# Moving the row and context loads onto the sync queue and prefetching them ahead of each batch trip

A Trainium2 kernel in raw Bass, reviewed for correctness before it was run.

## The reference

~~~python
import numpy as np
import jax
import jax.numpy as jnp
def _softmax(x, axis=-1):
    return jax.nn.softmax(x, axis=axis)
def _gelu(x):
    return jax.nn.gelu(x, approximate=True)
def _silu(x):
    return jax.nn.silu(x)
def _sigmoid(x):
    return jax.nn.sigmoid(x)
def _layernorm(x, axis=-1, eps=1e-05):
    m = jnp.mean(x, axis=axis, keepdims=True)
    v = jnp.var(x, axis=axis, keepdims=True)
    return (x - m) / jnp.sqrt(v + eps)
def _scatter_add(tgt, idx, src, axis=0):
    return tgt.at[idx].add(src)
def _segment_sum(src, seg, n):
    return jax.ops.segment_sum(src, seg, n)
kernel_name = 'mk_flamingo_gated_d2_seqx_r4_f915b0'
def setup_inputs(seed: int=0):
    np.random.seed(seed)
    _w = jnp.asarray
    def _rec_inputs():
        import jax
        import jax.numpy as jnp
        _rk = jax.random.key(seed)
        x = -0.0002928 + 1 * jax.random.normal(jax.random.fold_in(_rk, 1), (2, 1024, 256), jnp.float32)
        _lenS = 1024 - jax.random.randint(jax.random.fold_in(_rk, 7), (2,), 0, max(1, 1024 // 4) + 1, jnp.int32)
        _lenS2 = 77 - jax.random.randint(jax.random.fold_in(_rk, 8), (2,), 0, max(1, 77 // 4) + 1, jnp.int32)
        _ctx_1024P = jax.random.normal(jax.random.fold_in(_rk, 11), (2, 16, 256), jnp.float32)
        _ctx_1024c = jax.random.dirichlet(jax.random.fold_in(_rk, 511), 0.3 * jnp.ones((16,), jnp.float32), (2, 77))
        _ctx_1024t = jnp.einsum('bsk,bkd->bsd', _ctx_1024c, _ctx_1024P)
        _ctx_1024t = _ctx_1024t * jax.lax.rsqrt(jnp.mean(jnp.square(_ctx_1024t)) + 1e-12) * 0.953939
        ctx_1024 = 2.81802e-05 + 1.00001 * (_ctx_1024t + 0.3 * jax.random.normal(jax.random.fold_in(_rk, 611), (2, 77, 256), jnp.float32))
        _validS = jnp.arange(1024)[None, :] < _lenS[:, None]
        _validS2 = jnp.arange(77)[None, :] < _lenS2[:, None]
        _causal = jnp.tril(jnp.ones((1024, 1024), dtype=bool))
        mask_BxS2_bk0 = jnp.logical_not(jnp.broadcast_to(_validS2[:, :], (2, 77)))
        mask_1xSxS2_ff0 = jnp.where(jnp.ones((1, 1024, 77), dtype=bool), 0.0, -1000000000.0).astype(jnp.float32)
        _g = jax.random.normal(jax.random.fold_in(_rk, 9001), (2, 2), jnp.float32)
        _g = jnp.sign(_g) * jnp.maximum(jnp.abs(_g), 1.0) + (_g == 0) * 1.0
        g_xattn = _g[0]
        g_ffn = _g[1]
        return (x, ctx_1024, mask_BxS2_bk0, mask_1xSxS2_ff0, g_xattn, g_ffn)
    x, ctx_1024, mask_BxS2_bk0, mask_1xSxS2_ff0, g_xattn, g_ffn = _rec_inputs()
    def _L0_xattn_setup():
        import jax, jax.numpy as jnp
        import numpy as np
        NUM_HEADS, NUM_KV, HEAD_DIM, WIDTH = (4, 1, 64, 256)
        MASK_FILL = -2.3819763e+38
        def _apply_rope(x, positions, max_wavelength=10000.0):
            d = x.shape[-1]
            freq_exp = 2.0 / d * jnp.arange(d // 2, dtype=jnp.float32)
            timescale = max_wavelength ** freq_exp
            radians = positions[..., None].astype(jnp.float32) / timescale
            radians = radians[..., None, :]
            sin, cos = (jnp.sin(radians), jnp.cos(radians))
            x1, x2 = jnp.split(x, 2, axis=-1)
            out = jnp.concatenate([x1 * cos - x2 * sin, x2 * cos + x1 * sin], axis=-1)
            return out.astype(x.dtype)
        def _rmsnorm(x, scale):
            var = jnp.mean(jnp.square(x.astype(jnp.float32)), axis=-1, keepdims=True)
            normed = x * jax.lax.rsqrt(var + 1e-06)
            return (normed * (1 + scale)).astype(x.dtype)
        key = jax.random.key(seed)
        ks = jax.random.split(key, 7)
        B, T, S = (8, 128, 512)
        return {'x': jax.random.normal(ks[0], (B, T, WIDTH), jnp.float32), 'mem_seq': jax.random.normal(ks[1], (B, S, WIDTH), jnp.float32), 'mem_mask': jax.random.randint(ks[2], (B, S), 0, 2).astype(bool), 'rms_scale': jax.random.normal(ks[3], (WIDTH,), jnp.float32) * 0.02, 'q_w': jax.random.normal(ks[4], (NUM_HEADS, WIDTH, HEAD_DIM), jnp.float32) / np.sqrt(WIDTH), 'kv_w': jax.random.normal(ks[5], (2, NUM_KV, WIDTH, HEAD_DIM), jnp.float32) / np.sqrt(WIDTH), 'out_w': jax.random.normal(ks[6], (NUM_HEADS, HEAD_DIM, WIDTH), jnp.float32) / np.sqrt(NUM_HEADS * HEAD_DIM)}
    _L0_xattn_all = _L0_xattn_setup()
    _L0_xattn_in = {k: v for k, v in _L0_xattn_all.items() if k in ('rms_scale', 'q_w', 'kv_w', 'out_w')}
    del _L0_xattn_all
    def _L0_ffn_setup():
        import jax, jax.numpy as jnp
        import numpy as np
        N_EMBD = 256
        N_STATE = 1024
        key = jax.random.key(seed)
        k_x, k_w1, k_b1, k_w2, k_b2 = jax.random.split(key, 5)
        x = jax.random.normal(k_x, (4, 512, N_EMBD), dtype=jnp.float32)
        w1 = jax.random.normal(k_w1, (N_EMBD, N_STATE), dtype=jnp.float32) * (1.0 / np.sqrt(N_EMBD))
        b1 = jax.random.normal(k_b1, (N_STATE,), dtype=jnp.float32) * 0.02
        w2 = jax.random.normal(k_w2, (N_STATE, N_EMBD), dtype=jnp.float32) * (1.0 / np.sqrt(N_STATE))
        b2 = jax.random.normal(k_b2, (N_EMBD,), dtype=jnp.float32) * 0.02
        return {'x': x, 'w1': w1, 'b1': b1, 'w2': w2, 'b2': b2}
    _L0_ffn_all = _L0_ffn_setup()
    _L0_ffn_in = {k: v for k, v in _L0_ffn_all.items() if k in ('w1', 'b1', 'w2', 'b2')}
    del _L0_ffn_all
    def _L1_xattn_setup():
        import jax, jax.numpy as jnp
        import numpy as np
        B, S, D_IN, D_MODEL = (4, 512, 256, 256)
        key = jax.random.key(seed)
        ks = jax.random.split(key, 8)
        glorot = np.sqrt(6.0 / (D_IN + D_MODEL))
        inp = {'q': jax.random.normal(ks[0], (B, S, D_IN), dtype=jnp.float32), 'k': jax.random.normal(ks[1], (B, S, D_IN), dtype=jnp.float32), 'v': jax.random.normal(ks[2], (B, S, D_IN), dtype=jnp.float32), 'mask': jnp.zeros((1, S, S), dtype=jnp.float32), 'kernel_q': jax.random.uniform(ks[3], (1, 1, D_IN, D_MODEL), jnp.float32, -glorot, glorot), 'kernel_k': jax.random.uniform(ks[4], (1, 1, D_IN, D_MODEL), jnp.float32, -glorot, glorot), 'kernel_v': jax.random.uniform(ks[5], (1, 1, D_IN, D_MODEL), jnp.float32, -glorot, glorot), 'bias_q': 0.05 * jax.random.normal(ks[6], (D_MODEL,), dtype=jnp.float32), 'bias_k': 0.05 * jax.random.normal(ks[7], (D_MODEL,), dtype=jnp.float32), 'bias_v': 0.05 * jax.random.normal(jax.random.fold_in(key, 7), (D_MODEL,), dtype=jnp.float32)}
        return inp
    _L1_xattn_all = _L1_xattn_setup()
    _L1_xattn_in = {k: v for k, v in _L1_xattn_all.items() if k in ('kernel_q', 'kernel_k', 'kernel_v', 'bias_q', 'bias_k', 'bias_v')}
    del _L1_xattn_all
    def _L1_ffn_setup():
        import jax, jax.numpy as jnp
        import numpy as np
        D_MODEL, D_FF, NUM_EXPERTS, RANK, TOP_K = (256, 1024, 8, 16, 2)
        B, S = (8, 512)
        def _expert_ffn(h, wi_w, wo_w, A, Bm):
            inter = jnp.einsum('bsd,fd->bsf', h, wi_w)
            lora = jnp.einsum('bsr,fr->bsf', jnp.einsum('bsd,rd->bsr', h, A), Bm)
            inter = jax.nn.relu(inter + lora)
            return jnp.einsum('bsf,df->bsd', inter, wo_w)
        key = jax.random.key(seed)
        ks = jax.random.split(key, 8)
        hidden_states = jax.random.normal(ks[0], (B, S, D_MODEL), dtype=jnp.float32)
        wi_w = jax.random.normal(ks[1], (D_FF, D_MODEL), dtype=jnp.float32) * (1.0 / np.sqrt(D_MODEL))
        wo_w = jax.random.normal(ks[2], (D_MODEL, D_FF), dtype=jnp.float32) * (1.0 / np.sqrt(D_FF))
        lora_As = jax.random.uniform(ks[3], (NUM_EXPERTS, RANK, D_MODEL), dtype=jnp.float32, minval=-1.0, maxval=1.0) / np.sqrt(D_MODEL)
        lora_Bs = jax.random.normal(ks[4], (NUM_EXPERTS, D_FF, RANK), dtype=jnp.float32) * 0.02
        top_k_indices = jnp.arange(TOP_K, dtype=jnp.int32)
        top_k_values = jax.random.uniform(ks[5], (TOP_K,), dtype=jnp.float32)
        return {'hidden_states': hidden_states, 'wi_w': wi_w, 'wo_w': wo_w, 'lora_As': lora_As, 'lora_Bs': lora_Bs, 'top_k_indices': top_k_indices, 'top_k_values': top_k_values}
    _L1_ffn_all = _L1_ffn_setup()
    _L1_ffn_in = {k: v for k, v in _L1_ffn_all.items() if k in ('wi_w', 'wo_w', 'lora_As', 'lora_Bs', 'top_k_indices', 'top_k_values')}
    del _L1_ffn_all
    return {'x': x, 'ctx_1024': ctx_1024, 'mask_BxS2_bk0': mask_BxS2_bk0, 'mask_1xSxS2_ff0': mask_1xSxS2_ff0, 'g_xattn': g_xattn, 'g_ffn': g_ffn, 'L0_xattn_rms_scale': _L0_xattn_in['rms_scale'], 'L0_xattn_q_w': _L0_xattn_in['q_w'], 'L0_xattn_kv_w': _L0_xattn_in['kv_w'], 'L0_xattn_out_w': _L0_xattn_in['out_w'], 'L0_ffn_w1': _L0_ffn_in['w1'], 'L0_ffn_b1': _L0_ffn_in['b1'], 'L0_ffn_w2': _L0_ffn_in['w2'], 'L0_ffn_b2': _L0_ffn_in['b2'], 'L1_xattn_kernel_q': _L1_xattn_in['kernel_q'], 'L1_xattn_kernel_k': _L1_xattn_in['kernel_k'], 'L1_xattn_kernel_v': _L1_xattn_in['kernel_v'], 'L1_xattn_bias_q': _L1_xattn_in['bias_q'], 'L1_xattn_bias_k': _L1_xattn_in['bias_k'], 'L1_xattn_bias_v': _L1_xattn_in['bias_v'], 'L1_ffn_wi_w': _L1_ffn_in['wi_w'], 'L1_ffn_wo_w': _L1_ffn_in['wo_w'], 'L1_ffn_lora_As': _L1_ffn_in['lora_As'], 'L1_ffn_lora_Bs': _L1_ffn_in['lora_Bs'], 'L1_ffn_top_k_indices': _L1_ffn_in['top_k_indices'], 'L1_ffn_top_k_values': _L1_ffn_in['top_k_values']}
def reference(x, ctx_1024, mask_BxS2_bk0, mask_1xSxS2_ff0, g_xattn, g_ffn, L0_xattn_rms_scale, L0_xattn_q_w, L0_xattn_kv_w, L0_xattn_out_w, L0_ffn_w1, L0_ffn_b1, L0_ffn_w2, L0_ffn_b2, L1_xattn_kernel_q, L1_xattn_kernel_k, L1_xattn_kernel_v, L1_xattn_bias_q, L1_xattn_bias_k, L1_xattn_bias_v, L1_ffn_wi_w, L1_ffn_wo_w, L1_ffn_lora_As, L1_ffn_lora_Bs, L1_ffn_top_k_indices, L1_ffn_top_k_values):
    import jax
    import jax.numpy as jnp
    def _L0_xattn_ref(x, mem_seq, mem_mask, rms_scale, q_w, kv_w, out_w):
        import jax, jax.numpy as jnp
        import numpy as np
        NUM_HEADS, NUM_KV, HEAD_DIM, WIDTH = (4, 1, 64, 256)
        MASK_FILL = -2.3819763e+38
        def _apply_rope(x, positions, max_wavelength=10000.0):
            d = x.shape[-1]
            freq_exp = 2.0 / d * jnp.arange(d // 2, dtype=jnp.float32)
            timescale = max_wavelength ** freq_exp
            radians = positions[..., None].astype(jnp.float32) / timescale
            radians = radians[..., None, :]
            sin, cos = (jnp.sin(radians), jnp.cos(radians))
            x1, x2 = jnp.split(x, 2, axis=-1)
            out = jnp.concatenate([x1 * cos - x2 * sin, x2 * cos + x1 * sin], axis=-1)
            return out.astype(x.dtype)
        def _rmsnorm(x, scale):
            var = jnp.mean(jnp.square(x.astype(jnp.float32)), axis=-1, keepdims=True)
            normed = x * jax.lax.rsqrt(var + 1e-06)
            return (normed * (1 + scale)).astype(x.dtype)
        B, S, _ = mem_seq.shape
        T = x.shape[1]
        G = NUM_HEADS // NUM_KV
        xn = _rmsnorm(x, rms_scale)
        mn = _rmsnorm(mem_seq, rms_scale)
        q = jnp.einsum('BTD,NDH->BTNH', xn, q_w)
        kv = jnp.einsum('BSD,cKDH->cBSKH', mn, kv_w)
        k, v = (kv[0], kv[1])
        q_pos = jnp.broadcast_to(jnp.arange(S, T + S), (B, T))
        k_pos = jnp.broadcast_to(jnp.arange(S), (B, S))
        q = _apply_rope(q, q_pos) * HEAD_DIM ** (-0.5)
        k = _apply_rope(k, k_pos)
        q = q.reshape(B, T, NUM_KV, G, HEAD_DIM)
        logits = jnp.einsum('BTKGH,BSKH->BKGTS', q, k, preferred_element_type=jnp.float32)
        masked = jnp.where(mem_mask[:, None, None, None, :], logits, MASK_FILL)
        probs = jax.nn.softmax(masked, axis=-1).astype(x.dtype)
        enc = jnp.einsum('BKGTS,BSKH->BTKGH', probs, v).reshape(B, T, NUM_HEADS, HEAD_DIM)
        return jnp.einsum('BTNH,NHD->BTD', enc, out_w)
    def _L0_ffn_ref(x, w1, b1, w2, b2):
        import jax, jax.numpy as jnp
        import numpy as np
        N_EMBD = 256
        N_STATE = 1024
        h = jax.nn.gelu(jnp.einsum('bse,eh->bsh', x, w1) + b1, approximate=False)
        return jnp.einsum('bsh,he->bse', h, w2) + b2
    def _L1_xattn_ref(q, k, v, mask, kernel_q, kernel_k, kernel_v, bias_q, bias_k, bias_v):
        import jax, jax.numpy as jnp
        import numpy as np
        B, S, D_IN, D_MODEL = (4, 512, 256, 256)
        Wq, Wk, Wv = (kernel_q[0, 0], kernel_k[0, 0], kernel_v[0, 0])
        qp = jax.nn.relu(jnp.einsum('bsd,de->bse', q, Wq) + bias_q)
        kp = jax.nn.relu(jnp.einsum('bsd,de->bse', k, Wk) + bias_k)
        vp = jax.nn.relu(jnp.einsum('bsd,de->bse', v, Wv) + bias_v)
        scores = jax.nn.relu(jnp.einsum('bqe,bke->bqk', qp, kp))
        dk = jnp.asarray(kp.shape[-1], dtype=scores.dtype)
        logits = scores / jnp.sqrt(dk) + mask
        out = jax.nn.relu(jnp.einsum('bqk,bke->bqe', logits, vp))
        return out
    def _L1_ffn_ref(hidden_states, wi_w, wo_w, lora_As, lora_Bs, top_k_indices, top_k_values):
        import jax, jax.numpy as jnp
        import numpy as np
        D_MODEL, D_FF, NUM_EXPERTS, RANK, TOP_K = (256, 1024, 8, 16, 2)
        B, S = (8, 512)
        def _expert_ffn(h, wi_w, wo_w, A, Bm):
            inter = jnp.einsum('bsd,fd->bsf', h, wi_w)
            lora = jnp.einsum('bsr,fr->bsf', jnp.einsum('bsd,rd->bsr', h, A), Bm)
            inter = jax.nn.relu(inter + lora)
            return jnp.einsum('bsf,df->bsd', inter, wo_w)
        out = jnp.zeros_like(hidden_states)
        for k in range(top_k_values.shape[0]):
            A = jnp.take(lora_As, top_k_indices[k], axis=0)
            Bm = jnp.take(lora_Bs, top_k_indices[k], axis=0)
            out = out + top_k_values[k] * _expert_ffn(hidden_states, wi_w, wo_w, A, Bm)
        return out
    x = x + jnp.tanh(g_xattn[0]) * _L0_xattn_ref(_layernorm(x, axis=-1), ctx_1024, mask_BxS2_bk0, L0_xattn_rms_scale, L0_xattn_q_w, L0_xattn_kv_w, L0_xattn_out_w)
    x = x + jnp.tanh(g_ffn[0]) * _L0_ffn_ref(_layernorm(x, axis=-1), L0_ffn_w1, L0_ffn_b1, L0_ffn_w2, L0_ffn_b2)
    x = x + jnp.tanh(g_xattn[1]) * _L1_xattn_ref(_layernorm(x, axis=-1), ctx_1024, ctx_1024, mask_1xSxS2_ff0, L1_xattn_kernel_q, L1_xattn_kernel_k, L1_xattn_kernel_v, L1_xattn_bias_q, L1_xattn_bias_k, L1_xattn_bias_v)
    x = x + jnp.tanh(g_ffn[1]) * _L1_ffn_ref(_layernorm(x, axis=-1), L1_ffn_wi_w, L1_ffn_wo_w, L1_ffn_lora_As, L1_ffn_lora_Bs, L1_ffn_top_k_indices, L1_ffn_top_k_values)
    return x
_drawn_inputs = setup_inputs
def setup_inputs(seed=0):
    import zlib
    import numpy as np
    out = dict(_drawn_inputs(seed))
    spreads = {'g_ffn': (-1.0, 0.6)}
    factors = {'L0_xattn_rms_scale': 64.0,
     'L0_ffn_b1': 64.0,
     'L0_ffn_b2': 61.748,
     'L1_xattn_bias_q': 23.277,
     'L1_xattn_bias_k': 21.002,
     'L1_ffn_wi_w': 6.708,
     'L1_ffn_wo_w': 5.32,
     'L1_ffn_lora_As': 8.0,
     'L1_ffn_lora_Bs': 8.0,
     'L1_ffn_top_k_values': 8.0,
     'L0_xattn_q_w': 4.07,
     'L0_ffn_w1': 2.961}
    for name, (base, spread) in spreads.items():
        noise = np.random.default_rng([zlib.crc32(name.encode()), seed]).standard_normal(out[name].shape)
        drawn = base * np.exp(spread * noise) if base else spread * noise
        out[name] = jnp.asarray(drawn.astype(out[name].dtype))
    for name, factor in factors.items():
        out[name] = (out[name] * factor).astype(out[name].dtype)
    return out
~~~

## The kernel before

This version passed the check below.

Parts that the change does not touch are left out, as marked.

~~~python
from contextlib import ExitStack
import numpy as np
import concourse.bass as bass
from concourse import mybir
F32 = mybir.dt.float32
F32R = mybir.dt.float32r
BF16 = mybir.dt.bfloat16
I32 = mybir.dt.int32
U8 = mybir.dt.uint8
ALU = mybir.AluOpType
ACT = mybir.ActivationFunctionType
AX_X = mybir.AxisListType.X
P = 128
BATCH, SEQ, D = 2, 1024, 256
CTX = 77
HEADS, HEAD = 4, 64
PAIR = 2 * CTX
LOGITS = HEADS * CTX
PCH = -(-LOGITS // 3)
PPAD = 3 * PCH
FF = 1024
FCH = FF // P
DCH = D // P
GROUP = 512
TILES = GROUP // P
A, B = 0, 1
EXPERTS, RANK = 8, 16
LORA = 3 * 2 * RANK
RING = 3
MASK_FILL = -2.3819763e+38
LN_EPS, RMS_EPS = 1e-5, 1e-6
C_ID, C_RMS, C_B1, C_GATE, C_BQ, C_BK, C_V, C_LANE = 0, 128, 130, 138, 142, 144, 146, 148
C_B2 = C_LANE + LORA
C_BV = C_B2 + D
C_FILL = C_BV + D
C_END = C_FILL + 2
PREP = {"wq0": 5, "bk16": 8, "gb2": 9, "pick": 16, "wq1": 18, "la": 20, "lb0": 24, "lbd": 28}
# ... lines 38 to 83 left out
PLAN = plan()
TILES_OF = {
# ... lines 86 to 99 left out
SIDE = [t for s in PLAN if s[0] in TILES_OF for t in TILES_OF[s[0]](*s[1:])]
assert len(SIDE) % 2 == 0
CHUNKS = [(l, g, c) for l in range(2) for g in (A, B) for c in range(FCH)]
class Signal:
    def __init__(self, sem, keys):
        self.sem, self.keys = sem, list(keys)
        self.number = {k: n for n, k in enumerate(self.keys)}
    def at(self, i, *key):
        return i * len(self.keys) + (self.number[key] + 1)
def gated_flamingo(nc, t_in, x_out):
    with ExitStack() as ctx:
        def sb(name, shape, dt=F32):
            return ctx.enter_context(nc.sbuf_tensor(name, shape, dt))
        def sem(name):
            return ctx.enter_context(nc.semaphore(name))
        def signal(name, keys):
            return Signal(sem(name), keys)
        small = sb("small", [P, C_END])
        rope_q = sb("rope_q", [P, SEQ // P, 2, HEAD])
        rope_k = sb("rope_k", [CTX, 2, 2 * HEAD])
# ... lines 120 to 139 left out
        topk = sb("topk", [P, 2], I32)
        topk16 = sb("topk16", [P, 2])
        pick = sb("pick", [P, 3, LORA])
        ones3 = sb("ones3", [3, P], BF16)
        ctx_rows = sb("ctx_rows", [CTX, D])
        ctx_T = sb("ctx_T", [P, DCH, CTX])
        mask0 = sb("mask0", [3, CTX], U8)
        mask_row = sb("mask_row", [3, LOGITS], BF16)
        c_st, c_mv, c_sq, c_rms = sb("c_st", [CTX, 6]), sb("c_mv", [CTX, 2]), sb("c_sq", [CTX, 2]), sb("c_rms", [CTX, 1])
        kv = sb("kv", [CTX, 4 * HEAD])
        k_cos, k_sin = sb("k_cos", [CTX, 2 * HEAD]), sb("k_sin", [CTX, 2 * HEAD])
        kb_h, kb_l = sb("kb_h", [P, PAIR], F32R), sb("kb_l", [P, PAIR], F32R)
        v_pad = sb("v_pad", [P, 2, PPAD])
        vo_h, vo_l = sb("vo_h", [PCH, 3, D], F32R), sb("vo_l", [PCH, 3, D], F32R)
        kp_f = sb("kp_f", [P, DCH, CTX])
        kp_h, kp_l = sb("kp_h", [P, DCH, CTX], F32R), sb("kp_l", [P, DCH, CTX], F32R)
        vp_f = sb("vp_f", [CTX, D])
        vp_h, vp_l = sb("vp_h", [CTX, D], F32R), sb("vp_l", [CTX, D], F32R)
        x = sb("x", [P, 2, TILES, D])
        xn = sb("xn", [P, TILES, D])
        T_h = [sb(f"T_h{g}", [P, DCH, GROUP], F32R) for g in (A, B)]
        T_l = [sb(f"T_l{g}", [P, DCH, GROUP], F32R) for g in (A, B)]
        T3_h, T3_l = sb("T3_h", [P, GROUP], F32R), sb("T3_l", [P, GROUP], F32R)
        def pT_h(g, k):
            return T_h[g][0:PCH, k, :] if k < DCH else T3_h[0:PCH, :]
        def pT_l(g, k):
            return T_l[g][0:PCH, k, :] if k < DCH else T3_l[0:PCH, :]
        q_h, q_l = sb("q_h", [P, 2, GROUP], F32R), sb("q_l", [P, 2, GROUP], F32R)
        probs = sb("probs", [P, TILES, PPAD])
        wide = sb("wide", [P, 2, GROUP])
        st, mv = sb("st", [P, TILES, 6]), sb("mv", [P, TILES, 2])
        var, rstd = sb("var", [P, TILES]), sb("rstd", [P, TILES])
        peak = sb("peak", [P, TILES, HEADS])
        total, inv = sb("total", [P, TILES, HEADS]), sb("inv", [P, TILES, HEADS])
        u3 = [sb(f"u3_{g}", [LORA, GROUP], F32R) for g in (A, B)]
        hid = sb("hid", [P, RING, GROUP])
        hid_h, hid_l = sb("hid_h", [P, RING, GROUP], F32R), sb("hid_l", [P, RING, GROUP], F32R)
        r0 = sb("r0", [P, 2, GROUP])
        flat1 = probs[:, :, :].rearrange("p t s -> p (t s)")[:, 0:2 * GROUP]
        wq0_stage = wide[:, 0, :].rearrange("p (c n) -> p c n", c=DCH)
        wq1_stage = wide[:, 1, :].rearrange("p (c n) -> p c n", c=DCH)
        lora_b = r0[:, :, :].rearrange("p h n -> p (h n)")
        lora_a = hid[:, 0, 0:D]
        side = [ctx.enter_context(nc.psum_tensor(f"side{i}", [P, 512], F32)) for i in range(2)]
        up = [ctx.enter_context(nc.psum_tensor(f"up{i}", [P, 512], F32)) for i in range(2)]
        att_acc = [ctx.enter_context(nc.psum_tensor(f"att_acc{i}", [P, 512], F32)) for i in range(2)]
        ffn_acc = [ctx.enter_context(nc.psum_tensor(f"ffn_acc{i}", [P, 512], F32)) for i in range(2)]
        in_small, in_rope, in_wq0, in_wq1, in_ctxw = sem("in_small"), sem("in_rope"), sem("in_wq0"), sem("in_wq1"), sem("in_ctxw")
        in_outw, in_lora, in_mask1 = sem("in_outw"), sem("in_lora"), sem("in_mask1")
        in_piece = [sem("in_piece0"), sem("in_piece1")]
        piece_hi, piece_lo = sem("piece_hi"), sem("piece_lo")
        prep_dve, prep_act, prep_pool, prep_pe = sem("prep_dve"), sem("prep_act"), sem("prep_pool"), sem("prep_pe")
        GS = (A, B)
        ctx_in, x_in, x_stored = sem("ctx_in"), [sem("x_inA"), sem("x_inB")], [sem("x_stA"), sem("x_stB")]
        def stages(kind):
            return [s for s in PLAN if s[0] == kind]
        norms = [(l, g) for _, l, g in stages("norm")]
        lnT = [(l, g, c) for l, g in norms for c in range(DCH)]
        order_g = {k: [s[1] for s in stages(k)] for k in ("q", "qT", "lg", "soft", "pT", "pv", "res0", "qp", "sc", "out", "res1", "u")}
        side_full = signal("side_full", SIDE)
        acc_full = signal("acc_full", [(s[0], s[1], b) for s in PLAN if s[0] in ("pv", "out") for b in range(2)])
        up_full = signal("up_full", [k for k in CHUNKS])
        delta_full = signal("delta_full", [k for k in CHUNKS if k[0] == 1])
        down_full = signal("down_full", [k for k in CHUNKS])
        xT_hi, xT_lo = signal("xT_hi", lnT), signal("xT_lo", lnT)
        stats, moments, var_ok = signal("stats", norms), signal("moments", norms), signal("var_ok", norms)
        rstd_ok, xn_ok = signal("rstd_ok", norms), signal("xn_ok", norms)
        rot = signal("rot", [(g, h) for g in order_g["q"] for h in range(2)])
        rot_sum = signal("rot_sum", rot.keys)
        qT_hi, qT_lo = signal("qT_hi", rot.keys), signal("qT_lo", rot.keys)
        lg_max = signal("lg_max", [(g, t) for g in order_g["lg"] for t in range(TILES)])
        lg_sub = signal("lg_sub", lg_max.keys)
        exp_ok, sum_ok, inv_ok, prob_ok = (signal(n, [(g,) for g in order_g["soft"]]) for n in ("exp_ok", "sum_ok", "inv_ok", "prob_ok"))
        pT_hi = signal("pT_hi", [(g, k) for g in order_g["pT"] for k in range(3)])
        pT_lo = signal("pT_lo", pT_hi.keys)
        x_att0 = signal("x_att0", [(g, b) for g in order_g["res0"] for b in range(2)])
        x_bias = signal("x_bias", [(g,) for l, g in norms if l == 1])
        qp_ok = signal("qp_ok", [(g, c) for g in order_g["qp"] for c in range(DCH)])
        qp_hi, qp_lo = signal("qp_hi", qp_ok.keys), signal("qp_lo", qp_ok.keys)
        sc_ok, sc_hi, sc_lo = (signal(n, [(g,) for g in order_g["sc"]]) for n in ("sc_ok", "sc_hi", "sc_lo"))
        out_ok = signal("out_ok", [(g, b) for g in order_g["res1"] for b in range(2)])
        x_att1 = signal("x_att1", out_ok.keys)
        u_hi, u_lo = signal("u_hi", [(g,) for g in order_g["u"]]), signal("u_lo", [(g,) for g in order_g["u"]])
        act_ok = signal("act_ok", CHUNKS)
        second = signal("second", [k for k in CHUNKS if k[0] == 1])
        mixed = signal("mixed", [k for k in CHUNKS if k[0] == 1])
        hid_hi0 = signal("hid_hi0", [k for k in CHUNKS if k[0] == 0])
        hid_hi1 = signal("hid_hi1", [k for k in CHUNKS if k[0] == 1])
        hid_lo = signal("hid_lo", CHUNKS)
        x_ffn = signal("x_ffn", [(l, g, b) for l in range(2) for g in GS for b in range(2)])
        c_step = signal("c_step", [(n,) for n in ("stats", "moments", "square", "eps", "mask", "kv", "cos", "sin", "rot")])
        c_rms_ok = signal("c_rms_ok", [()])
        kvT_hi, kvT_lo = signal("kvT_hi", [()]), signal("kvT_lo", [()])
        vo_hi, vo_lo = signal("vo_hi", [(0,), (1,)]), signal("vo_lo", [(0,), (1,)])
        kp_ok, kp_hi, kp_lo = signal("kp_ok", [()]), signal("kp_hi", [()]), signal("kp_lo", [()])
        vp_sum, vp_ok, vp_hi, vp_lo = (signal(n, [()]) for n in ("vp_sum", "vp_ok", "vp_hi", "vp_lo"))
        def freed(tile):
            kind, key = tile[0], tile[1:]
            return {"lnT": (xT_lo, key), "q": (rot, key), "qT": (qT_lo, key), "lg": (lg_sub, key), "pT": (pT_lo, key),
                    "qp": (qp_ok, key), "sc": (sc_ok, key), "u": (u_lo, key), "kv": (c_step, ("kv",)),
                    "kvT": (kvT_lo, ()), "vo": (vo_lo, key), "kp": (kp_ok, ()), "vp": (vp_sum, ())}[kind]
        side_of = {tile: side[n % 2] for n, tile in enumerate(SIDE)}
        slot = {k: n % RING for n, k in enumerate(CHUNKS)}
        before = {k: CHUNKS[n - RING] for n, k in enumerate(CHUNKS) if n >= RING}
        PIECES = [(w_h, w_l, a) for w_h, w_l in ((w1_h, w1_l), (w2_h, w2_l), (wi_h, wi_l), (wo_h, wo_l)) for a in range(2)]
        def half_of(w, a):
            return w[:, a, :] if w.shape[1] == DCH else w[:, a * (FCH // 2):(a + 1) * (FCH // 2), :].rearrange("p c n -> p (c n)")
        block = ctx.enter_context(nc.Block())
        @block.sync
        def _(sp):
            sp.dma_start(small[:, :], t_in["small"]).then_inc(in_small, 16)
            with sp.Fori(0, BATCH) as i:
                sp.wait_ge(x_stored[A], i * 16)
                sp.dma_start(x[:, A, :, :], t_in["x"][bass.ds(i, 1), A, :, :, :].rearrange("o t p d -> p (o t) d")).then_inc(x_in[A], 16)
                sp.wait_ge(vp_sum.sem, i)
                sp.dma_start(ctx_rows[:, :], t_in["ctx"][bass.ds(i, 1), :, :].rearrange("o s d -> (o s) d")).then_inc(ctx_in, 16)
                sp.dma_start(ctx_T[:, :, :], t_in["ctx_T"][bass.ds(i, 1), :, :, :].rearrange("o p c s -> p (o c) s")).then_inc(ctx_in, 16)
                sp.dma_start(mask0[:, :], t_in["mask0"][bass.ds(i, 1), :, :].rearrange("o a s -> (o a) s")).then_inc(ctx_in, 16)
                sp.wait_ge(x_ffn.sem, x_ffn.at(i, 1, A, 1))
                sp.dma_start(x_out[bass.ds(i, 1), A, :, :, :].rearrange("o t p d -> p (o t) d"), x[:, A, :, :]).then_inc(x_stored[A], 16)
            sp.wait_ge(x_stored[A], 16 * BATCH)
            sp.wait_ge(x_stored[B], 16 * BATCH)
        @block.gpsimd
        def _(pool):
            nc.gpsimd.memset(minus_half[:, :], -0.5).then_inc(prep_pool, 1)
            nc.gpsimd.memset(ones3[:, :], 1.0).then_inc(prep_pool, 1)
            nc.gpsimd.memset(kb_h[:, :].bitcast(F32), 0.0).then_inc(prep_pool, 1)
            nc.gpsimd.memset(kb_l[:, :].bitcast(F32), 0.0).then_inc(prep_pool, 1)
            nc.gpsimd.memset(v_pad[:, :, :], 0.0).then_inc(prep_pool, 1)
            nc.gpsimd.memset(probs[:, :, LOGITS:PPAD], 0.0).then_inc(prep_pool, 1)
            pool.wait_ge(prep_pool, 6)
            with pool.Fori(0, BATCH) as i:
                for stage_ in PLAN:
                    kind, key = stage_[0], stage_[1:]
                    if kind == "norm":
                        l, g = key
                        pool.wait_ge(var_ok.sem, var_ok.at(i, l, g))
                        nc.gpsimd.tensor_tensor(rstd[:, :], var[:, :], minus_half[:, :], ALU.pow).then_inc(rstd_ok.sem, 1)
                        if l == 1:
                            pool.wait_ge(xn_ok.sem, xn_ok.at(i, l, g))
                            pool.wait_ge(prep_dve, PREP["gb2"])
                            nc.gpsimd.tensor_tensor(x[:, g, :, :], x[:, g, :, :],
                                                    gb2[:, :].unsqueeze(1).broadcast_to([P, TILES, D]), ALU.add).then_inc(x_bias.sem, 1)
                    elif kind == "kv":
                        pool.wait_ge(c_step.sem, c_step.at(i, "eps"))
                        nc.gpsimd.tensor_tensor(c_rms[:, :], c_sq[:, 1:2], minus_half[0:CTX, 0:1], ALU.pow).then_inc(c_rms_ok.sem, 1)
                    elif kind == "q":
                        g, = key
                        for h in range(2):
                            pool.wait_ge(rot.sem, rot.at(i, g, h))
                            nc.gpsimd.tensor_tensor(xn[:, 2 * h:2 * h + 2, :].rearrange("p t d -> p (t d)"),
                                                    flat1[:, h * 512:(h + 1) * 512], wide[:, h, :], ALU.add).then_inc(rot_sum.sem, 1)
                    elif kind == "qp":
                        g, = key
                        for c in range(DCH):
                            pool.wait_ge(qp_hi.sem, qp_hi.at(i, g, c))
                            nc.gpsimd.tensor_tensor(q_l[:, c, :], flat1[:, c * 512:(c + 1) * 512], q_h[:, c, :].bitcast(F32),
                                                    ALU.subtract).then_inc(qp_lo.sem, 1)
                    elif kind == "res1":
                        g, = key
                        for b in range(2):
                            pool.wait_ge(out_ok.sem, out_ok.at(i, g, b))
                            rows = x[:, g, 2 * b:2 * b + 2, :].rearrange("p t d -> p (t d)")
                            nc.gpsimd.tensor_tensor(rows, rows, wide[:, b, :], ALU.add).then_inc(x_att1.sem, 1)
                    elif kind == "up0" or kind == "delta1":
                        l, (g, c) = int(kind == "delta1"), key
                        s = slot[l, g, c]
                        hi = hid_hi1 if l else hid_hi0
                        pool.wait_ge(hi.sem, hi.at(i, l, g, c))
                        nc.gpsimd.tensor_tensor(hid_l[:, s, :], hid[:, s, :], hid_h[:, s, :].bitcast(F32), ALU.subtract).then_inc(hid_lo.sem, 1)
        @block.scalar
        def _(act):
            act.dma_start(wq0_stage[:, :, :], t_in["wq0"]).then_inc(in_wq0, 16)
            act.dma_start(rope_q[:, :, :, :], t_in["rope_q"]).then_inc(in_rope, 16)
            act.dma_start(rope_k[:, :, :], t_in["rope_k"]).then_inc(in_rope, 16)
            act.dma_start(wkv0[:, :, :], t_in["wkv0"]).then_inc(in_ctxw, 16)
            act.dma_start(wk1[:, :, :], t_in["wk1"]).then_inc(in_ctxw, 16)
            act.dma_start(wv1[:, :, :], t_in["wv1"]).then_inc(in_ctxw, 16)
            act.dma_start(out_w[:, :, :], t_in["out_w"]).then_inc(in_outw, 16)
            act.dma_start(lora_a[:, :], t_in["lora_a"]).then_inc(in_lora, 16)
            act.dma_start(lora_b, t_in["lora_b"]).then_inc(in_lora, 16)
            act.dma_start(topk[:, :], t_in["topk"]).then_inc(in_lora, 16)
            act.dma_start(wq1_stage[:, :, :], t_in["wq1"]).then_inc(in_wq1, 16)
            act.dma_start(mask1[:, :], t_in["mask1"]).then_inc(in_mask1, 16)
            for n in range(2):
                act.dma_start(stage[:, n, :], t_in["pieces"][n]).then_inc(in_piece[n], 16)
            act.wait_ge(in_small, 16)
            nc.scalar.activation(gate[:, :], small[:, C_GATE:C_GATE + 4], ACT.Tanh).then_inc(prep_act, 1)
            for n, (w_h, w_l, a) in enumerate(PIECES):
                act.wait_ge(in_piece[n % 2], 16 * (n // 2 + 1))
                nc.scalar.activation(half_of(w_h, a), stage[:, n % 2, :], ACT.Copy).then_inc(piece_hi, 1)
                if n + 2 < len(PIECES):
                    act.wait_ge(piece_lo, n + 1)
                    act.dma_start(stage[:, n % 2, :], t_in["pieces"][n + 2]).then_inc(in_piece[n % 2], 16)
            with act.Fori(0, BATCH) as i:
                act.wait_ge(x_stored[B], i * 16)
                act.dma_start(x[:, B, :, :], t_in["x"][bass.ds(i, 1), B, :, :, :].rearrange("o t p d -> p (o t) d")).then_inc(x_in[B], 16)
                for stage_ in PLAN:
                    kind, key = stage_[0], stage_[1:]
                    if kind == "lnT":
                        l, g = key
                        for c in range(DCH):
                            act.wait_ge(side_full.sem, side_full.at(i, "lnT", l, g, c))
                            nc.scalar.activation(T_h[g][:, c, :], side_of["lnT", l, g, c][:, :], ACT.Copy).then_inc(xT_hi.sem, 1)
                    elif kind == "qT":
                        g, = key
                        for p in range(2):
                            act.wait_ge(side_full.sem, side_full.at(i, "qT", g, p))
                            nc.scalar.activation(q_h[:, p, :], side_of["qT", g, p][:, :], ACT.Copy).then_inc(qT_hi.sem, 1)
                    elif kind == "soft":
                        g, = key
                        act.wait_ge(lg_sub.sem, lg_sub.at(i, g, TILES - 1))
                        nc.scalar.activation(probs[:, :, 0:LOGITS], probs[:, :, 0:LOGITS], ACT.Exp).then_inc(exp_ok.sem, 1)
                    elif kind == "pT":
                        g, = key
                        for k in range(3):
                            act.wait_ge(side_full.sem, side_full.at(i, "pT", g, k))
                            nc.scalar.activation(pT_h(g, k), side_of["pT", g, k][0:PCH, :], ACT.Copy).then_inc(pT_hi.sem, 1)
                    elif kind == "kvT":
                        act.wait_ge(side_full.sem, side_full.at(i, "kvT"))
                        bank = side_of["kvT",]
                        for h in range(2):
                            rows = slice(h * HEAD, (h + 1) * HEAD)
                            nc.scalar.activation(kb_h[rows, h * CTX:(h + 1) * CTX], bank[rows, 0:CTX], ACT.Copy)
                            for p in range(2):
                                at = (2 * p + h) * CTX
                                last = nc.scalar.activation(v_pad[rows, p, at:at + CTX], bank[rows, P:P + CTX], ACT.Copy)
                        last.then_inc(kvT_hi.sem, 1)
                    elif kind == "vo":
                        for n in range(2):
                            cols = 2 - n
                            act.wait_ge(side_full.sem, side_full.at(i, "vo", n))
                            nc.scalar.activation(vo_h[:, 2 * n:2 * n + cols, :].rearrange("p k d -> p (k d)"),
                                                 side_of["vo", n][0:PCH, 0:cols * D], ACT.Copy).then_inc(vo_hi.sem, 1)
                    elif kind == "kp":
                        act.wait_ge(side_full.sem, side_full.at(i, "kp"))
                        act.wait_ge(prep_dve, PREP["bk16"])
                        for c in range(DCH):
                            last = nc.scalar.activation(kp_f[:, c, :], side_of["kp",][:, c * CTX:(c + 1) * CTX], ACT.Relu,
                                                        bias=bk16[:, c:c + 1], scale=1.0 / D ** 0.5)
                        last.then_inc(kp_ok.sem, 1)
                        act.wait_ge(kp_ok.sem, kp_ok.at(i))
                        nc.scalar.activation(kp_h[:, :, :], kp_f[:, :, :], ACT.Copy).then_inc(kp_hi.sem, 1)
                    elif kind == "vp":
                        act.wait_ge(vp_ok.sem, vp_ok.at(i))
                        nc.scalar.activation(vp_h[:, :], vp_f[:, :], ACT.Copy).then_inc(vp_hi.sem, 1)
                    elif kind == "qp":
                        g, = key
                        for c in range(DCH):
                            act.wait_ge(side_full.sem, side_full.at(i, "qp", g, c))
                            nc.scalar.activation(flat1[:, c * 512:(c + 1) * 512], side_of["qp", g, c][:, :], ACT.Relu,
                                                 bias=small[:, C_BQ + c:C_BQ + c + 1]).then_inc(qp_ok.sem, 1)
                            act.wait_ge(qp_ok.sem, qp_ok.at(i, g, c))
                            nc.scalar.activation(q_h[:, c, :], flat1[:, c * 512:(c + 1) * 512], ACT.Copy).then_inc(qp_hi.sem, 1)
                    elif kind == "sc":
                        g, = key
                        act.wait_ge(sc_ok.sem, sc_ok.at(i, g))
                        nc.scalar.activation(T_h[g][0:CTX, 0, :], wide[0:CTX, 0, :], ACT.Copy).then_inc(sc_hi.sem, 1)
                    elif kind == "u":
                        g, = key
                        act.wait_ge(side_full.sem, side_full.at(i, "u", g))
                        nc.scalar.activation(u3[g][:, :], side_of["u", g][0:LORA, :], ACT.Copy).then_inc(u_hi.sem, 1)
                    elif kind == "up0":
                        g, c = key
                        s = slot[0, g, c]
                        act.wait_ge(up_full.sem, up_full.at(i, 0, g, c))
                        if (0, g, c) in before:
                            act.wait_ge(hid_lo.sem, hid_lo.at(i, *before[0, g, c]))
                        nc.scalar.activation(hid[:, s, :], up[c % 2][:, :], ACT.Gelu, bias=small[:, C_B1 + c:C_B1 + c + 1]).then_inc(act_ok.sem, 1)
                    elif kind == "base1":
                        g, c = key
                        act.wait_ge(up_full.sem, up_full.at(i, 1, g, c))
                        if c >= 2 or g == B:
                            prev = (1, g, c - 2) if c >= 2 else (1, A, FCH + c - 2)
                            act.wait_ge(mixed.sem, mixed.at(i, *prev))
                        nc.scalar.activation(r0[:, c % 2, :], up[c % 2][:, :], ACT.Relu).then_inc(act_ok.sem, 1)
                    elif kind == "delta1":
                        g, c = key
                        s = slot[1, g, c]
                        act.wait_ge(mixed.sem, mixed.at(i, 1, g, c))
                        act.wait_ge(down_full.sem, down_full.at(i, *before[1, g, c]))
                        nc.scalar.activation(hid_h[:, s, :], hid[:, s, :], ACT.Copy).then_inc(hid_hi1.sem, 1)
                act.wait_ge(x_ffn.sem, x_ffn.at(i, 1, B, 1))
                act.dma_start(x_out[bass.ds(i, 1), B, :, :, :].rearrange("o t p d -> p (o t) d"), x[:, B, :, :]).then_inc(x_stored[B], 16)
        @block.vector
        def _(dve):
            did = [0]
            def prep(ins, name=None):
                did[0] += 1
                ins.then_inc(prep_dve, 1)
                if name:
                    assert PREP[name] == did[0], (name, did[0])
                dve.wait_ge(prep_dve, did[0])
            v = nc.vector
            dve.wait_ge(in_small, 16)
            prep(v.tensor_scalar(rms1[:, :], small[:, C_RMS:C_RMS + DCH], 1.0, None, ALU.add))
            dve.wait_ge(in_wq0, 16)
            for c in range(DCH):
                prep(v.tensor_scalar(wq0_stage[:, c, :], wq0_stage[:, c, :], rms1[:, c:c + 1], None, ALU.mult))
            prep(v.tensor_copy(wq0_h[:, :, :], wq0_stage[:, :, :]))
            prep(v.tensor_tensor(wq0_l[:, :, :], wq0_stage[:, :, :], wq0_h[:, :, :].bitcast(F32), ALU.subtract), "wq0")
            dve.wait_ge(in_ctxw, 48)
            for c in range(DCH):
                prep(v.tensor_scalar(wkv0[:, c, :], wkv0[:, c, :], rms1[:, c:c + 1], None, ALU.mult))
            prep(v.tensor_scalar(bk16[:, :], small[:, C_BK:C_BK + DCH], 1.0 / D ** 0.5, None, ALU.mult), "bk16")
            dve.wait_ge(prep_act, 1)
            prep(v.tensor_scalar(gb2[:, :], small[:, C_B2:C_B2 + D], gate[:, 2:3], None, ALU.mult), "gb2")
            dve.wait_ge(in_lora, 48)
            prep(v.tensor_scalar(topk16[:, :], topk[:, :], float(RANK), None, ALU.mult))
            lane = small[:, C_LANE:C_LANE + LORA].rearrange("p (b k r) -> p b k r", b=3, k=2)
            hot = [pick[:, n, :].rearrange("p (b k r) -> p b k r", b=3, k=2) for n in range(3)]
            prep(v.memset(pick[:, :, :], 0.0))
# ... lines 452 to 471 left out
            for n, (w_h, w_l, a) in enumerate(PIECES):
                dve.wait_ge(piece_hi, n + 1)
                v.tensor_tensor(half_of(w_l, a), stage[:, n % 2, :], half_of(w_h, a).bitcast(F32), ALU.subtract).then_inc(piece_lo, 1)
            with dve.Fori(0, BATCH) as i:
                for stage_ in PLAN:
                    kind, key = stage_[0], stage_[1:]
                    if kind == "norm":
                        l, g = key
                        if l == 0:
                            dve.wait_ge(x_in[g], i * 16 + 16)
                        elif l == 1:
                            dve.wait_ge(x_att0.sem, x_att0.at(i, g, 1))
                        elif l == 2:
                            dve.wait_ge(x_ffn.sem, x_ffn.at(i, 0, g, 1))
                        else:
                            dve.wait_ge(x_att1.sem, x_att1.at(i, g, 1))
# ... lines 488 to 509 left out
                    elif kind == "kv":
# ... lines 511 to 518 left out
                        for h in range(HEADS):
                            last = v.tensor_scalar(mask_row[:, h * CTX:(h + 1) * CTX], mask0[:, :], small[0:3, C_FILL:C_FILL + 1],
                                                   small[0:3, C_FILL + 1:C_FILL + 2], ALU.mult, ALU.add)
                        last.then_inc(c_step.sem, 1)
                        dve.wait_ge(side_full.sem, side_full.at(i, "kv"))
# ... lines 524 to 550 left out
                    elif kind == "vp":
                        dve.wait_ge(side_full.sem, side_full.at(i, "vp"))
                        v.tensor_tensor(vp_f[:, :], side_of["vp",][0:CTX, 0:D], small[0:CTX, C_BV:C_BV + D], ALU.add).then_inc(vp_sum.sem, 1)
                        dve.wait_ge(vp_sum.sem, vp_sum.at(i))
                        v.tensor_scalar(vp_f[:, :], vp_f[:, :], 0.0, None, ALU.max).then_inc(vp_ok.sem, 1)
                        dve.wait_ge(vp_hi.sem, vp_hi.at(i))
# ... lines 557 to 634 left out
                    elif kind == "delta1":
# ... lines 636 to 638 left out
                        dve.wait_ge(hid_lo.sem, hid_lo.at(i, *before[1, g, c]))
                        v.tensor_scalar(hid[:, s, :], up[c % 2][:, :], 0.0, small[:, C_V + 1:C_V + 2], ALU.max, ALU.mult).then_inc(second.sem, 1)
                        dve.wait_ge(second.sem, second.at(i, 1, g, c))
                        v.scalar_tensor_tensor(hid[:, s, :], r0[:, c % 2, :], small[:, C_V:C_V + 1], hid[:, s, :], ALU.mult, ALU.add).then_inc(mixed.sem, 1)
                    elif kind == "resf":
                        l, g = key
# ... lines 645 to 647 left out
                        for b in range(2):
                            rows = x[:, g, 2 * b:2 * b + 2, :].rearrange("p t d -> p (t d)")
                            v.scalar_tensor_tensor(rows, ffn_acc[b][:, :], gate[:, 2 + l:3 + l], rows, ALU.mult, ALU.add).then_inc(x_ffn.sem, 1)
        @block.tensor
        def _(pe):
            ident = small[:, C_ID:C_ID + P]
            def mm(out, lhsT, rhs, start=False, stop=False):
                return nc.tensor.matmul(out, lhsT, rhs, start=start, stop=stop, skip_group_check=True)
            def split_mm(out, terms, start=True, stop=True):
                n = 3 * len(terms)
                for k, (lh, ll, rh, rl) in enumerate(terms):
                    for m, (a, b) in enumerate(((lh, rh), (lh, rl), (ll, rh))):
# ... lines 660 to 671 left out
            pe.wait_ge(prep_pool, 6)
            with pe.Fori(0, BATCH) as i:
                def claim(tile):
                    n = SIDE.index(tile)
# ... lines 676 to 679 left out
                for stage_ in PLAN:
# ... lines 681 to 825 left out
                    elif kind == "down":
                        l, g, c = key
                        s = slot[l, g, c]
                        if c == 0:
                            pe.wait_ge(piece_lo, 8 if l else 4)
                            if (l, g) != (0, A):
                                prev = (l, A) if g == B else (0, B)
                                pe.wait_ge(x_ffn.sem, x_ffn.at(i, *prev, 1))
                        pe.wait_ge(hid_lo.sem, hid_lo.at(i, l, g, c))
                        w_h, w_l = (wo_h, wo_l) if l else (w2_h, w2_l)
# ... lines 836 to 854 left out
_ORDER = ["small", "x", "ctx", "ctx_T", "mask0", "wq0", "rope_q", "rope_k", "wkv0", "wk1", "wv1", "out_w",
          "lora_a", "lora_b", "topk", "wq1", "mask1", "pieces"]
def kernel(x, ctx_1024, mask_BxS2_bk0, mask_1xSxS2_ff0, g_xattn, g_ffn,
# ... lines 858 to 861 left out
           L1_ffn_wi_w, L1_ffn_wo_w, L1_ffn_lora_As, L1_ffn_lora_Bs, L1_ffn_top_k_indices, L1_ffn_top_k_values):
    import concourse.bacc as _bacc
    from concourse.bass_utils import run_bass_kernel_spmd as _run
    def rows(w):
        w = np.asarray(w)
        return w.reshape(-1, P, w.shape[-1]).transpose(1, 0, 2)
    def everywhere(v):
        return np.broadcast_to(np.asarray(v), (P, np.asarray(v).size))
    small = np.zeros((P, C_END), np.float32)
    small[:, C_ID:C_ID + P] = np.eye(P, dtype=np.float32)
    small[:, C_RMS:C_RMS + DCH] = np.asarray(L0_xattn_rms_scale).reshape(DCH, P).T
    small[:, C_B1:C_B1 + FCH] = np.asarray(L0_ffn_b1).reshape(FCH, P).T
    small[:, C_GATE:C_GATE + 2] = everywhere(g_xattn)
    small[:, C_GATE + 2:C_GATE + 4] = everywhere(g_ffn)
    small[:, C_BQ:C_BQ + DCH] = np.asarray(L1_xattn_bias_q).reshape(DCH, P).T
    small[:, C_BK:C_BK + DCH] = np.asarray(L1_xattn_bias_k).reshape(DCH, P).T
    small[:, C_V:C_V + 2] = everywhere(L1_ffn_top_k_values)
    small[:, C_LANE:C_LANE + LORA] = np.arange(P)[:, None] - np.arange(LORA)[None, :] % RANK
    small[:, C_B2:C_B2 + D] = everywhere(L0_ffn_b2)
    small[:, C_BV:C_BV + D] = everywhere(L1_xattn_bias_v)
    for p, part in enumerate(_fill_parts()):
        small[p, C_FILL], small[p, C_FILL + 1] = -part, part
    kv_w = np.asarray(L0_xattn_kv_w)[:, 0]
    ctx = np.asarray(ctx_1024)
# ... lines 886 to 889 left out
    arrays = {
        "small": small,
        "x": np.asarray(x).reshape(BATCH, 2, TILES, P, D),
        "ctx": ctx,
        "ctx_T": ctx.transpose(0, 2, 1).reshape(BATCH, DCH, P, CTX).transpose(0, 2, 1, 3),
        "mask0": np.broadcast_to(mask0[:, None, :], (BATCH, 3, CTX)),
        "wq0": rows(np.asarray(L0_xattn_q_w).transpose(1, 0, 2).reshape(D, D)),
        "rope_q": _rope(CTX + np.arange(SEQ), 1.0).reshape(SEQ // P, P, 2, HEAD).transpose(1, 0, 2, 3),
# ... lines 898 to 912 left out
    t_in = {n: nc.dram_tensor(f"in_{n}", a.shape, U8 if a.dtype == bool else mybir.dt.from_np(a.dtype), kind="ExternalInput").ap() for n, a in arrays.items()}
    x_out = nc.dram_tensor("out_x", (BATCH, 2, TILES, P, D), F32, kind="ExternalOutput").ap()
    gated_flamingo(nc, t_in, x_out)
    r = _run(nc, [{f"in_{n}": a for n, a in arrays.items()}], core_ids=[0])
    return r.results[0]["out_x"].reshape(BATCH, SEQ, D)
~~~

## The change

The change gathers the loads of x for both groups on the sync engine, so that the scalar engine no longer issues the group B load behind its weight pieces. The first batch's rows and context are started before the loop. Inside a loop of BATCH - 1 trips, the next batch's context is fetched as soon as the current context has been consumed, and each half of x is reloaded as soon as its store has landed. The last store of group A moves behind the loop.

~~~diff
--- before.py
+++ after.py
@@ -246,18 +246,31 @@
             return w[:, a, :] if w.shape[1] == DCH else w[:, a * (FCH // 2):(a + 1) * (FCH // 2), :].rearrange("p c n -> p (c n)")
         block = ctx.enter_context(nc.Block())
         @block.sync
         def _(sp):
-            sp.dma_start(small[:, :], t_in["small"]).then_inc(in_small, 16)
-            with sp.Fori(0, BATCH) as i:
-                sp.wait_ge(x_stored[A], i * 16)
-                sp.dma_start(x[:, A, :, :], t_in["x"][bass.ds(i, 1), A, :, :, :].rearrange("o t p d -> p (o t) d")).then_inc(x_in[A], 16)
-                sp.wait_ge(vp_sum.sem, i)
+            def load_context(i):
                 sp.dma_start(ctx_rows[:, :], t_in["ctx"][bass.ds(i, 1), :, :].rearrange("o s d -> (o s) d")).then_inc(ctx_in, 16)
                 sp.dma_start(ctx_T[:, :, :], t_in["ctx_T"][bass.ds(i, 1), :, :, :].rearrange("o p c s -> p (o c) s")).then_inc(ctx_in, 16)
                 sp.dma_start(mask0[:, :], t_in["mask0"][bass.ds(i, 1), :, :].rearrange("o a s -> (o a) s")).then_inc(ctx_in, 16)
+            def load_rows(i, g):
+                sp.dma_start(x[:, g, :, :], t_in["x"][bass.ds(i, 1), g, :, :, :].rearrange("o t p d -> p (o t) d")).then_inc(x_in[g], 16)
+            def store_rows(i, g):
+                sp.dma_start(x_out[bass.ds(i, 1), g, :, :, :].rearrange("o t p d -> p (o t) d"), x[:, g, :, :]).then_inc(x_stored[g], 16)
+            load_rows(0, A)
+            sp.dma_start(small[:, :], t_in["small"]).then_inc(in_small, 16)
+            load_context(0)
+            load_rows(0, B)
+            with sp.Fori(0, BATCH - 1) as i:
+                sp.wait_ge(vp_sum.sem, i + 1)
+                load_context(i + 1)
                 sp.wait_ge(x_ffn.sem, x_ffn.at(i, 1, A, 1))
-                sp.dma_start(x_out[bass.ds(i, 1), A, :, :, :].rearrange("o t p d -> p (o t) d"), x[:, A, :, :]).then_inc(x_stored[A], 16)
+                store_rows(i, A)
+                sp.wait_ge(x_stored[A], i * 16 + 16)
+                load_rows(i + 1, A)
+                sp.wait_ge(x_stored[B], i * 16 + 16)
+                load_rows(i + 1, B)
+            sp.wait_ge(x_ffn.sem, BATCH * len(x_ffn.keys) - 2)
+            store_rows(BATCH - 1, A)
             sp.wait_ge(x_stored[A], 16 * BATCH)
             sp.wait_ge(x_stored[B], 16 * BATCH)
         @block.gpsimd
         def _(pool):
@@ -331,10 +344,8 @@
                 if n + 2 < len(PIECES):
                     act.wait_ge(piece_lo, n + 1)
                     act.dma_start(stage[:, n % 2, :], t_in["pieces"][n + 2]).then_inc(in_piece[n % 2], 16)
             with act.Fori(0, BATCH) as i:
-                act.wait_ge(x_stored[B], i * 16)
-                act.dma_start(x[:, B, :, :], t_in["x"][bass.ds(i, 1), B, :, :, :].rearrange("o t p d -> p (o t) d")).then_inc(x_in[B], 16)
                 for stage_ in PLAN:
                     kind, key = stage_[0], stage_[1:]
                     if kind == "lnT":
                         l, g = key
~~~

## The check

The check is the build for the chip, then a run in the instruction-level simulator with its race detector on. The run must end, and the outputs must be finite and agree with the reference within bounds. The ways it can end:

A. it passes
B. a data race: two accesses to the same memory (SBUF, PSUM or DRAM) that nothing orders, a PSUM bank conflict among them
C. a semaphore race: a wait that different increments can meet, or an increment or clear that is not ordered with a wait and can change what the wait sees
D. deadlock or hang: instructions wait on each other for ever, whether the build finds the cycle, the simulator stops, or the run times out
E. NaN or inf turns up in an output or on the way
F. wrong values: finite, but they differ from the reference by more than the check allows
G. a read of memory that was never written or still holds another tile's data, or an access out of bounds
H. the build refuses the kernel: no space, an operand or instruction that the hardware rules do not allow, or a check of the builder such as low-precision accumulation
I. the chip stops the program with an error

## The review, before the run

**Context buffers (`ctx_rows`, `ctx_T`, `mask0`).** This place deserves the least trust. Previously the second context load sat behind `sp.wait_ge(x_stored[A], i * 16)`, which covered nearly all of trip 0. Now only `sp.wait_ge(vp_sum.sem, i + 1)` guards it.
- `vp_sum` rises once per trip, on the vector add that follows `side_full.at(i, "vp")`. The wait for 1 therefore means that the vp matmuls of trip 0 are done.
- `ctx_rows` feeds the vector statistics, and `mask0` feeds the four `mask_row` writes in the `kv` stage. Both are earlier in the vector stream than vp, and the c_step chain runs between them.
- `ctx_T` is read on the tensor engine by kv, kp and vp. Matmuls complete in program order, so the guard holds if kp precedes vp in PLAN.
- PLAN is not shown. The branches, signals and `freed` all list kv, kvT, vo, kp, vp, and the old code already named vp as the release point.

**`ctx_in` counts.** There are three DMAs of 16 per trip, giving 48 and then 96. The second set is issued only after vp of trip 0, so it cannot help satisfy a trip 0 wait made by the kv or vp readers.

**x, group A.**
- `load_rows(0, A)` writes fresh memory and brings `x_in[A]` to 16.
- In the loop, SP waits for `x_ffn.at(0, 1, A, 1)`, which is 6. It then stores, waits for `x_stored[A]` at 16, and reloads, so `x_in[A]` reaches 32.
- The vector engine waits for `i * 16 + 16`, that is 16 and 32. These match.

**x, group B.**
- The scalar engine still stores after `x_ffn.at(i, 1, B, 1)`, which is 8 in trip 0.
- SP waits for `x_stored[B]` at 16 before `load_rows(i + 1, B)`. The reload therefore follows the store's read and the last vector write.
- The trip 1 store of B needs x_ffn at 16, hence `x_in[B]` at 32. The two stores cannot overlap on one semaphore.
- The first B load is now early. The visible staging aliases use `wide`, `r0`, `hid` and `probs`, not `x`.

**Last store.** x_ffn has 2·2·2 = 8 keys. `BATCH * len(x_ffn.keys) - 2` is 14, and `x_ffn.at(1, 1, A, 1)` is 8 + 6 = 14. The final waits for 32 on both store semaphores remain.

**Deadlock.** SP blocks in turn on vp of trip 0, x_ffn 6, its own store, and the scalar engine's store. None of these needs anything that SP issues later. Group A of trip 1 can start while SP waits for B's store. After the loop, SP needs x_ffn 14, and all the loads for that have been issued.

**Ordering lost from the scalar engine.** The wait for `x_stored[B]` at the head of its trip is gone. The wait on x_ffn 8 at the end of trip 0 stays, so its trip 1 writes to `kb_h`, `v_pad` and `hid` still follow the vector engine's trip 0.

**Tensor engine running ahead.** Early context data could let kv of trip 1 start sooner. It is still behind every trip 0 matmul in program order. The `ffn_acc` work of (0, A) needs hid values from trip 1, so it follows the scalar engine's x_ffn wait.

**Build.** Each engine has its own `Fori`, so one trip on SP beside two elsewhere is legal. `i + 1` as a wait value is what `vp_sum.at(i)` already produces. `bass.ds(0, 1)` and `bass.ds(i + 1, 1)` stay within the leading size of 2. Shapes and rearranges are unchanged.

**Numerics and uninitialised reads.** No arithmetic changes, and every consumer keeps its wait on `x_in` or `ctx_in`.

Chances: A 88%, B 5%, C 2%, D 1%, E 0.5%, F 1%, G 0.5%, H 1.5%, I 0.5%.

Forecast: A

## The result

The version passed the check.

## Which parts matter

Each of these was run through the same check:

- the change without its part at lines 258 to 259 (from `sp.wait_ge(x_ffn.sem, x_ffn.at(i, 1, A, 1))`) of the kernel before: deadlocked ("DeadlockException: Deadlock detected! / simulate(): machine quiescent with 33 timeline(s) still parked — deadlock: /   core 0 I-1485: parked on DeviceAcquire { device: Engine { engine: PE, component: WAIT_STAGE }, role: OTHER, parts: DeviceParts { mask: 65535, mode: 0 } }")
- the change without its part at lines 335 to 336 (from `act.wait_ge(x_stored[B], i * 16)`) of the kernel before: failed with a data race ("RaceCondition: Single-core race (core 0) / WRITE(x) without proper synchronization with prior op WRITE(x) that updates x_inB to 16, but this WRITE only waited on x_inB >= 0. Both are SDMA packets (numbered per (queue, engine) ring, over the whole run, in the order their producers registered them): prior is packets on HWDGE queue of SP (qSPDynamicHW) engines 0,1,2,3,4,5,6,7,8,9,10,11,12,13,14,15 (#5 on engine 0); current is packets on HWDGE queue of Activation (qActDynamicHW) engines 0,1,2,3,4,5,6,7,8,9,10,11,12,13,14,15 (#20 on engine 0): different DMA q")

## Why

The change passes because each reload inside the loop sits behind a wait that stands for the last use of the memory it overwrites, and because the pieces were moved together. The loads before the loop write fresh memory and need no such wait. Two of the places were tested by leaving a part out.

**Group B's load has one owner.** SP now starts it with `load_rows(0, B)`, and the scalar engine's load at the head of its trip is deleted. With that deletion left out, the run failed with a race. The message names a write of x on the SP queue that takes x_inB to 16, and a second write of x on the Activation queue that waited only for x_inB >= 0. In trip 0 the old guard was `act.wait_ge(x_stored[B], i * 16)`, a wait for 0, so it held nothing back. Deleting the two scalar lines is therefore part of the correctness of the move.

**Trip 1's rows arrive.** The vector engine waits for `i * 16 + 16` on `x_in[g]`, which is 32 in trip 1. The second 16 comes from `load_rows(i + 1, A)` and `load_rows(i + 1, B)` inside the one-trip loop. With the part at lines 258 to 259 left out, the run deadlocked. Read as restoring the old store line, that variant has no second load of either half and no second store of group A. The vector engine would then wait for 32 on `x_in`, and SP would wait for 32 on `x_stored[A]` after its loop. The message shown names only a parked PE wait stage, so this chain is read from the code.

**A half is not overwritten while its store reads it.** SP waits for `x_stored[A]` and `x_stored[B]` at `i * 16 + 16`, which is 16, just before each reload. The store of A follows x_ffn at 6 and the store of B follows x_ffn at 8, so the vector engine's last writes of each half come first. For B, keeping the old form `i * 16` in the new place would wait for 0 and let the reload race the scalar engine's store (not run).

**The final store of A.** `x_ffn` has 8 keys and rises 8 per trip. `BATCH * len(x_ffn.keys) - 2` is 14, which equals 8 + 6, the count after the second half of A in layer 1 of trip 1. One less would release the store before that second half is written (not run).

**The context prefetch.** `sp.wait_ge(vp_sum.sem, i + 1)` waits for 1 before the second context overwrites `ctx_rows`, `ctx_T` and `mask0`. `vp_sum` is raised by the vector add after `side_full` for "vp". Earlier vector reads are earlier in that stream, and matmuls finish in program order. The old wait, `i`, would be 0 here and would let the load overwrite data not yet read (not run). The order of the kv, kp and vp stages in PLAN is among the lines left out. The clean run under the race detector is what supports it.

**SP cannot block itself.** Inside the loop SP waits, in code order, for vp of trip 0, x_ffn 6, its own store of A, and the scalar engine's store of B. None of these needs a load that SP issues later, and the waits after the loop come behind all of its loads.

No run varies the `vp_sum` guard, the value 14 or the `x_stored` waits on their own. No timing is shown, so whether the prefetch saves anything is open.

## On a chip

The pass says nothing of speed on a chip, and no timing is shown. The three context loads share `ctx_in`; the Trainium skill's page "DMA: Bandwidth & Descriptors" says that only the full count shows that data has landed, so the consumers' waits, which are among the lines left out, should be for all 48 and 96.

## The review in hindsight

The forecast of A was right. The deciding step was the pairing of loads with waits for both halves: "so `x_in[A]` reaches 32", and for B "SP waits for `x_stored[B]` at 16 before `load_rows(i + 1, B)`". The count of 14 for the last store was also worked out correctly, and the deadlock paragraph listed SP's waits in code order. The deadlocked run agrees with that pairing.

The review named the context guard as the place that deserves the least trust and closed it by stream order. It said openly that the stage order in PLAN was not visible. The passing run supports that reading, though no run removed that guard alone.

One gap is small. The deletion in the scalar engine was treated only as a wait lost. The review did not say that its load had to go because SP now issues the same one, which is what the second run shows. The removed `dma_start` into `x[:, B, :, :]`, the added `load_rows(0, B)` and the trip 0 wait for 0 show it.

## What to carry to other kernels

When a load moves to another engine's queue, check that the old issue point is gone: a guard of the form `i * 16` waits for 0 in the first trip and orders nothing there, as the race above shows. When a loop is peeled to BATCH - 1 trips, count the loads and stores before, inside and after it against the largest value each consumer waits for; a missing last load can show up as a deadlock. The Trainium skill's page "DMA: Bandwidth & Descriptors" adds that queue order does not order dependent DMAs, and a reload of memory that a store on another queue reads needs a wait that shows that store complete, such as one for its full count.
